# Attention phase: the VectorE row-maximum negation and split is spread over the score units that follow it, and the turn and send slots are rederived from the new schedule

A Trainium2 kernel in raw Bass, reviewed for correctness before it was run.

## The reference

~~~python
import numpy as np
import jax
import jax.numpy as jnp
def _softmax(x, axis=-1):
    return jax.nn.softmax(x, axis=axis)
def _gelu(x):
    return jax.nn.gelu(x, approximate=True)
def _silu(x):
    return jax.nn.silu(x)
def _sigmoid(x):
    return jax.nn.sigmoid(x)
def _layernorm(x, axis=-1, eps=1e-05):
    m = jnp.mean(x, axis=axis, keepdims=True)
    v = jnp.var(x, axis=axis, keepdims=True)
    return (x - m) / jnp.sqrt(v + eps)
def _scatter_add(tgt, idx, src, axis=0):
    return tgt.at[idx].add(src)
def _segment_sum(src, seg, n):
    return jax.ops.segment_sum(src, seg, n)
kernel_name = 'mk_macaron_d1_jaxref_r4_9c28f5'
def setup_inputs(seed: int=0):
    np.random.seed(seed)
    _w = jnp.asarray
    def _L0_attn_setup():
        import jax, jax.numpy as jnp
        import numpy as np
        E = 256
        HID = 256
        H = 16
        D = HID // H
        ROPE_BASE = 10000.0
        def _rope(t):
            S = t.shape[2]
            inv_freq = 1.0 / ROPE_BASE ** (jnp.arange(0, D, 2, dtype=jnp.float32) / D)
            ang = jnp.arange(S, dtype=jnp.float32)[:, None] * inv_freq[None, :]
            cos, sin = (jnp.cos(ang), jnp.sin(ang))
            t1, t2 = (t[..., 0::2], t[..., 1::2])
            r1 = t1 * cos - t2 * sin
            r2 = t1 * sin + t2 * cos
            return jnp.stack([r1, r2], axis=-1).reshape(t.shape).astype(t.dtype)
        key = jax.random.key(seed)
        ks = jax.random.split(key, 7)
        sc_in = 1.0 / np.sqrt(E)
        sc_hid = 1.0 / np.sqrt(HID)
        return {'x': jax.random.normal(ks[0], (2, 512, E), dtype=jnp.float32), 'Wq': jax.random.normal(ks[1], (HID, E), dtype=jnp.float32) * sc_in, 'Wk': jax.random.normal(ks[2], (HID, E), dtype=jnp.float32) * sc_in, 'Wv': jax.random.normal(ks[3], (HID, E), dtype=jnp.float32) * sc_in, 'bv': jax.random.normal(ks[4], (HID,), dtype=jnp.float32) * sc_in, 'Wo': jax.random.normal(ks[5], (E, HID), dtype=jnp.float32) * sc_hid, 'bo': jax.random.normal(ks[6], (E,), dtype=jnp.float32) * sc_hid}
    _L0_attn_in = _L0_attn_setup()
    def _L0_ffn_setup():
        import jax, jax.numpy as jnp
        import numpy as np
        import math
        BETA = 0.9
        THRESHOLD = 1.0
        NUM_STEPS = 5
        ALPHA = 2.0
        @jax.custom_vjp
        def spike_fn(u):
            return (u > 0).astype(u.dtype)
        def _spike_fwd(u):
            return (spike_fn(u), u)
        def _spike_bwd(u, g):
            s = jnp.pi / 2.0 * ALPHA * u
            return (g * (ALPHA / 2.0) / (1.0 + s * s),)
        spike_fn.defvjp(_spike_fwd, _spike_bwd)
        key = jax.random.key(seed)
        k1, k2, k3 = jax.random.split(key, 3)
        n_embd = 256
        x = jax.random.normal(k1, (4, 512, n_embd), dtype=jnp.float32)
        W_fc = jax.random.normal(k2, (4 * n_embd, n_embd), dtype=jnp.float32) / math.sqrt(n_embd)
        W_proj = jax.random.normal(k3, (n_embd, 4 * n_embd), dtype=jnp.float32) / math.sqrt(4 * n_embd)
        return {'x': x, 'W_fc': W_fc, 'W_proj': W_proj}
    _L0_ffn_in = _L0_ffn_setup()
    _d = {'L0_attn_x': _L0_attn_in['x'], 'L0_attn_Wq': _L0_attn_in['Wq'], 'L0_attn_Wk': _L0_attn_in['Wk'], 'L0_attn_Wv': _L0_attn_in['Wv'], 'L0_attn_bv': _L0_attn_in['bv'], 'L0_attn_Wo': _L0_attn_in['Wo'], 'L0_attn_bo': _L0_attn_in['bo'], 'L0_ffn_W_fc': _L0_ffn_in['W_fc'], 'L0_ffn_W_proj': _L0_ffn_in['W_proj']}
    _x0 = _d['L0_attn_x']
    _d['L0_attn_x'] = jax.random.normal(jax.random.fold_in(jax.random.key(seed), 1), (2, 2048, 256), dtype=_x0.dtype)
    del _x0
    return _d
def reference(L0_attn_x, L0_attn_Wq, L0_attn_Wk, L0_attn_Wv, L0_attn_bv, L0_attn_Wo, L0_attn_bo, L0_ffn_W_fc, L0_ffn_W_proj):
    def _L0_attn_ref(x, Wq, Wk, Wv, bv, Wo, bo):
        import jax, jax.numpy as jnp
        import numpy as np
        E = 256
        HID = 256
        H = 16
        D = HID // H
        ROPE_BASE = 10000.0
        def _rope(t):
            S = t.shape[2]
            inv_freq = 1.0 / ROPE_BASE ** (jnp.arange(0, D, 2, dtype=jnp.float32) / D)
            ang = jnp.arange(S, dtype=jnp.float32)[:, None] * inv_freq[None, :]
            cos, sin = (jnp.cos(ang), jnp.sin(ang))
            t1, t2 = (t[..., 0::2], t[..., 1::2])
            r1 = t1 * cos - t2 * sin
            r2 = t1 * sin + t2 * cos
            return jnp.stack([r1, r2], axis=-1).reshape(t.shape).astype(t.dtype)
        B, S, _ = x.shape
        scale = 1.0 / np.sqrt(D)
        q = jnp.einsum('bse,he->bsh', x, Wq).reshape(B, S, H, D).transpose(0, 2, 1, 3)
        k = jnp.einsum('bse,he->bsh', x, Wk).reshape(B, S, H, D).transpose(0, 2, 1, 3)
        v = (jnp.einsum('bse,he->bsh', x, Wv) + bv).reshape(B, S, H, D).transpose(0, 2, 1, 3)
        q = _rope(q)
        k = _rope(k)
        scores = jnp.einsum('bhsd,bhtd->bhst', q, k) * scale
        causal = jnp.triu(jnp.ones((S, S), dtype=bool), k=1)
        scores = jnp.where(causal, -jnp.inf, scores)
        probs = jax.nn.softmax(scores, axis=-1)
        out = jnp.einsum('bhst,bhtd->bhsd', probs, v)
        out = out.transpose(0, 2, 1, 3).reshape(B, S, HID)
        return jnp.einsum('bsh,eh->bse', out, Wo) + bo
    def _L0_ffn_ref(x, W_fc, W_proj):
        import jax, jax.numpy as jnp
        import numpy as np
        import math
        BETA = 0.9
        THRESHOLD = 1.0
        NUM_STEPS = 5
        ALPHA = 2.0
        @jax.custom_vjp
        def spike_fn(u):
            return (u > 0).astype(u.dtype)
        def _spike_fwd(u):
            return (spike_fn(u), u)
        def _spike_bwd(u, g):
            s = jnp.pi / 2.0 * ALPHA * u
            return (g * (ALPHA / 2.0) / (1.0 + s * s),)
        spike_fn.defvjp(_spike_fwd, _spike_bwd)
        h = jnp.square(jax.nn.relu(jnp.einsum('bsd,fd->bsf', x, W_fc)))
        y = jnp.einsum('bsf,df->bsd', h, W_proj)
        def step(mem, _):
            reset = jax.lax.stop_gradient(spike_fn(mem - THRESHOLD))
            mem_new = BETA * mem + y - reset * THRESHOLD
            spk = spike_fn(mem_new - THRESHOLD)
            return (mem_new, spk)
        mem0 = jnp.zeros_like(y)
        _, spks = jax.lax.scan(step, mem0, None, length=NUM_STEPS)
        return jnp.sum(spks, axis=0) / NUM_STEPS
    x = L0_attn_x
    x = x + 0.5 * _L0_ffn_ref(_layernorm(x, axis=-1), L0_ffn_W_fc, L0_ffn_W_proj)
    x = x + _L0_attn_ref(_layernorm(x, axis=-1), L0_attn_Wq, L0_attn_Wk, L0_attn_Wv, L0_attn_bv, L0_attn_Wo, L0_attn_bo)
    x = x + 0.5 * _L0_ffn_ref(_layernorm(x, axis=-1), L0_ffn_W_fc, L0_ffn_W_proj)
    return x
_drawn_inputs = setup_inputs
def setup_inputs(seed=0):
    import zlib
    import numpy as np
    out = dict(_drawn_inputs(seed))
    spreads = {}
    factors = {}
    for name, (base, spread) in spreads.items():
        noise = np.random.default_rng([zlib.crc32(name.encode()), seed]).standard_normal(out[name].shape)
        drawn = base * np.exp(spread * noise) if base else spread * noise
        out[name] = jnp.asarray(drawn.astype(out[name].dtype))
    for name, factor in factors.items():
        out[name] = (out[name] * factor).astype(out[name].dtype)
    return out
~~~

## The kernel before

This version passed the check below.

Parts that the change does not touch are left out, as marked.

~~~python
import concourse.bass as bass
from concourse import mybir
from contextlib import ExitStack
F32 = mybir.dt.float32
F32R = mybir.dt.float32r
BF16 = mybir.dt.bfloat16
ALU = mybir.AluOpType
ACT = mybir.ActivationFunctionType
AX = mybir.AxisListType
P = 128
E = 256
EC = E // P
F = 1024
FC = F // P
B = 2
S = 2048
TOK = B * S
CH = 512
T = CH // P
NC = TOK // CH
H = 16
D = 16
G = 4
NG = H // G
EPS = 1e-5
BETA = 0.9
THRESHOLD = 1.0
STEPS = 5
HB = 3
LAG = 2
QS, KS = (0, 0, 1, 1, 0, 2), (0, 1, 0, 1, 2, 0)
NT = len(QS)
KR = NT * D
KC = KR + 3
NEG = -3.0e38
def ffn_phase(nc, first, src, dst, w, io):
    tag = "a" if first else "c"
    with ExitStack() as ctx:
        def sb(name, shape, dt=F32):
            return ctx.enter_context(nc.sbuf_tensor(f"{name}_{tag}", shape, dt))
        def pb(name, shape, dt=F32):
            return ctx.enter_context(nc.psum_tensor(f"{name}_{tag}", shape, dt))
        def sem(name):
            return ctx.enter_context(nc.semaphore(f"{name}_{tag}"))
        PN = 3 * E if first else E
# ... lines 46 to 62 left out
        if first:
# ... lines 64 to 71 left out
            staged = [rest[:, :, :].rearrange("p t n -> p (t n)"), qk[:, :, :].rearrange("p t n -> p (t n)"),
                      rq[:, 0:3, :].rearrange("p t n -> p (t n)")]
        else:
            ain = sb("ain", [P, T, E])
            xb = sb("xb", [P, T, E])
# ... lines 77 to 88 left out
        if first:
            names += ["mid_" + n for n in norm_steps]
            names += ["res_in", "qk_done", "qk_evac", "v_done", "v_evac", "v_out", "rope_mul", "rope_done",
                      "p0_done", "p1_done", "rest_done", "p2_done", "fill_done", "fill_evac", "qkT_out"]
        else:
            names += ["a_in", "a_T", "a_hi", "a_evac", "o_done", "xb_done", "x2_done", "kept", "res_done"]
        s = {n: sem(n) for n in names}
        passed = [sem("passed_pool"), sem("passed_dve")]
        CONSTS = 16 * (4 if first else 2)
        SP = 3 * (STEPS - 1) + 1
        def rows(ap, c):
            return ap[bass.ds(c * CH, CH), :].rearrange("(t p) e -> p t e", p=P)
        def pipeline(eng, body):
            lo, hi, end = (3, NC - 1, NC + 2) if first else (2, NC - 1, NC + 1)
            def at(it, n):
                body(it, n + 1 < NC, n < NC, 1 <= n <= NC, first and n >= 2)
# ... lines 105 to 112 left out
        def _(sp):
            sp.dma_start(ident[:, :], w["ident"]).then_inc(s["const_in"], 16)
            sp.dma_start(bias[:, :], w["bv" if first else "bo"].partition_broadcast(P)).then_inc(s["const_in"], 16)
            if first:
                for tab, name in ((cosb, "cos"), (sinb, "sin")):
# ... lines 118 to 120 left out
            if not first:
                sp.dma_start(ain[:, :, :], rows(io["attn"], 0)).then_inc(s["a_in"], 16)
            for st, name in zip(staged, ("up", "down", "qkv" if first else "o")):
                m = w[name]
                sp.dma_start(st.rearrange("p (c n) -> p c n", n=m.shape[1]), m.rearrange("(c p) n -> p c n", p=P))\
                  .then_inc(s["w_in"], 16)
            def body(it, pre, ffn, post, tail):
                if pre:
                    if first:
                        sp.wait_ge(s["pre_norm"], it + 1)
                    else:
                        sp.wait_ge(s["xb_done"], it + 1)
                        sp.wait_ge(s["a_T"], it + 1)
# ... lines 134 to 156 left out
        def _(act):
# ... lines 158 to 169 left out
            def body(it, pre, ffn, post, tail):
                j = it - 2
                for f in range(FC):
                    if ffn:
                        n = it * FC + f
                        act.wait_ge(s["up_done"], n + 1)
                        if f >= 2 or post:
                            act.wait_ge(s["sq_done"], n - 1)
                        act.activation(relu[:, f % 2, :], ups[:, f % 2, :], ACT.Relu).then_inc(s["relu_done"], 1)
                        act.wait_ge(s["relu_done"], n + 1)
                        if f >= HB or post:
                            act.wait_ge(s["down_done"], n - HB + 1)
                        act.activation(h_hi[:, f % HB, :], relu[:, f % 2, :], ACT.Square).then_inc(s["hi_done"], 1)
# ... lines 183 to 232 left out
        def _(dve):
# ... lines 234 to 242 left out
            def norm(which, c, x, o, m, l):
# ... lines 244 to 255 left out
                for t in range(T):
                    last = dve.tensor_scalar(o[:, t, :], x[:, t, :], m[:, t, 0:1], l[:, 3, t:t + 1],
                                             ALU.subtract, ALU.mult)
                last.then_inc(s[which + "_norm"], 1)
            def low(which, c, hi, lo):
                dve.wait_ge(s[which + "_hi"], c + 1)
                dve.tensor_tensor(lo[:, :, :], tps[:, :, :], hi[:, :, :].bitcast(F32), ALU.subtract)\
                   .then_inc(s[which + "_evac"], 1)
            def spikes(c, k0, k1):
                for k in range(k0, k1):
                    step, what = (k - 1) // 3, (k - 1) % 3
                    cur, sign, above = (y, 1.0, ALU.is_gt) if step == 0 else (mem[:, (step - 1) % 2], -1.0, ALU.is_lt)
                    cur = cur[:, :, :] if step == 0 else cur
                    if k == 0:
                        dve.wait_ge(s["y_evac"], c + 1)
# ... lines 271 to 274 left out
                    dve.wait_ge(s["spike"], SP * c + k)
                    if what == 0:
                        dve.scalar_tensor_tensor(out=part[:, :, :], in0=cur, scalar=sign * BETA, in1=y[:, :, :],
                                                 op0=ALU.mult, op1=ALU.add).then_inc(s["spike"], 1)
                    elif what == 1:
                        dve.scalar_tensor_tensor(out=mem[:, step % 2], in0=cur, scalar=sign * THRESHOLD,
                                                 in1=part[:, :, :], op0=above, op1=ALU.subtract)\
                           .then_inc(s["spike"], 1)
                    else:
                        dve.scalar_tensor_tensor(out=count[:, :, :], in0=mem[:, step % 2], scalar=-THRESHOLD,
                                                 in1=count[:, :, :], op0=ALU.is_lt, op1=ALU.add)\
                           .then_inc(s["spike"], 1)
            def sum_(c):
                dve.wait_ge(s["count_T"], c + 1)
                if first:
                    dve.wait_ge(s["res_in"], 16 * (c + 1))
                else:
                    dve.wait_ge(s["res_done"], c + 1)
                dve.wait_ge(s["sum_out"], 16 * c)
# ... lines 294 to 303 left out
            def body(it, pre, ffn, post, tail):
                j = it - 2
                for f in range(FC):
                    if ffn:
                        n = it * FC + f
                        dve.wait_ge(s["sq_done"], n + 1)
                        dve.wait_ge(s["hi_done"], n + 1)
                        if f >= HB or post:
                            dve.wait_ge(s["down_done"], n - HB + 1)
                        dve.tensor_tensor(h_lo[:, f % HB, :], hsq[:, f % 2, :], h_hi[:, f % HB, :].bitcast(F32),
                                          ALU.subtract).then_inc(s["lo_done"], 1)
                    if first:
                        if post and f == 2:
# ... lines 317 to 326 left out
                        if tail and f == 4:
                            dve.wait_ge(s["p0_done"], j + 1)
                            dve.tensor_tensor(rest[:, :, :], rq[:, :, :], parts[:, 0, :, :], ALU.subtract)\
                               .then_inc(s["rest_done"], 1)
                        if tail and f == 5:
                            dve.wait_ge(s["p1_done"], j + 1)
                            dve.tensor_tensor(parts[:, 2, :, :], rest[:, :, :], parts[:, 1, :, :], ALU.subtract)\
                               .then_inc(s["p2_done"], 1)
                        if post and f == 6:
                            low("mid", it - 1, mT_hi, mT_lo)
                    else:
                        if post and f < 5:
                            spikes(it - 1, 3 * f, min(3 * f + 3, SP))
# ... lines 340 to 358 left out
            for i, (st, hi, lo) in enumerate(split):
                dve.wait_ge(s["w_hi"], i + 1)
                dve.tensor_tensor(lo, st, hi.bitcast(F32), ALU.subtract).then_inc(s["w_lo"], 1)
            if first:
                dve.wait_ge(s["x_in"], 16)
                norm_stats("pre", 0, xin, stats, mv, ln)
                norm("pre", 0, xin, xn, mv, ln)
            else:
                low("a", 0, mT_hi, mT_lo)
                attn_sum(0)
# ... lines 369 to 373 left out
        def _(pool):
            def rope(j, t):
# ... lines 376 to 378 left out
                def table(tab):
                    return tab[:, bass.ds(T * j + t, 1), :, :].rearrange("p o k i -> p (o k) i").unsqueeze(2)\
                        .broadcast_to([P, 2, H, D // 2])
                for n, (half, tab) in enumerate(((0, cosb), (1, sinb), (0, sinb), (1, cosb))):
# ... lines 383 to 387 left out
                p4 = prod[:, :, :].rearrange("p n (h i) -> p n h i", i=D // 2)
                pool.tensor_tensor(o[:, :, :, 0], p4[:, 0], p4[:, 1], ALU.subtract).then_inc(s["rope_done"], 1)
                pool.tensor_tensor(o[:, :, :, 1], p4[:, 2], p4[:, 3], ALU.add).then_inc(s["rope_done"], 1)
                pool.wait_ge(s["rope_done"], 2 * (T * j + t + 1))
# ... lines 392 to 407 left out
            def body(it, pre, ffn, post, tail):
                for f in range(FC):
                    if ffn:
                        n = it * FC + f
                        pool.wait_ge(s["relu_done"], n + 1)
                        if f >= 2 or post:
                            pool.wait_ge(s["lo_done"], n - 1)
                        pool.tensor_tensor(hsq[:, f % 2, :], relu[:, f % 2, :], relu[:, f % 2, :], ALU.mult)\
# ... lines 416 to 423 left out
            if first:
                pool.wait_ge(s["w_lo"], 3)
            else:
                add_bias(0)
            pipeline(pool, body)
        @block.tensor
        def _(pe):
            def up(it, f, post):
                n = it * FC + f
                if f == 0:
                    pe.wait_ge(s["pre_evac"], it + 1)
                if f >= 2 or post:
                    pe.wait_ge(s["relu_done"], n - 1)
                for i, (wt, x, c) in enumerate([(a, b, c) for c in range(EC) for a, b in
# ... lines 438 to 455 left out
            def count_turn(c, pre):
                pe.wait_ge(s["spike"], SP * (c + 1))
                pe.wait_ge(s["sum_done"], c)
                if first:
                    pe.wait_ge(s["qk_evac"], T * c)
                elif pre:
                    pe.wait_ge(s["x2_done"], c + 3)
                for t in range(T):
# ... lines 464 to 480 left out
            def project(out, t, c0, c1):
                for i, (wt, x, c) in enumerate([(a, b, c) for c in range(EC) for a, b in
                                                ((proj_hi, mT_hi), (proj_hi, mT_lo), (proj_lo, mT_hi))]):
                    last = pe.matmul(out, x[:, c, t * P:(t + 1) * P], wt[:, c, c0:c1],
                                     start=(i == 0), stop=(i == 3 * EC - 1))
                return last
            def attn_turn(c):
                pe.wait_ge(s["a_in"], 16 * (c + 1))
# ... lines 489 to 497 left out
            def body(it, pre, ffn, post, tail):
# ... lines 499 to 518 left out
                if pre:
                    pe.wait_ge(s["pre_norm"], it + 2)
                    if first:
                        pe.wait_ge(s["mid_evac"], it)
                    else:
                        pe.wait_ge(s["a_evac"], it + 2)
                    turn(xn, "pre_T")
# ... lines 526 to 533 left out
                if first and post:
# ... lines 535 to 545 left out
                    for t in range(T):
                        if t < 2:
                            if tail:
                                pe.wait_ge(s["fill_evac"], 6 * j + 5 + t)
                        else:
                            pe.wait_ge(s["qk_evac"], T * m + t - 1)
                        if t == 0:
                            pe.wait_ge(s["sum_done"], it)
                        project(gps[:, t % 2, :], t, 0, 2 * E).then_inc(s["qk_done"], 1)
                elif tail:
                    for k in range(2, 6):
                        fill(j, k)
# ... lines 558 to 566 left out
def attention_phase(nc, w, io):
    with ExitStack() as ctx:
        def sb(name, shape, dt=F32):
            return ctx.enter_context(nc.sbuf_tensor(name, shape, dt))
        def pb(name, shape, dt=F32):
            return ctx.enter_context(nc.psum_tensor(name, shape, dt))
        def sem(name):
            return ctx.enter_context(nc.semaphore(name))
        KB = S // P
        NJ = S // CH
        PAIRS = B * NG // 2
        PBUF = 4
        VW = 32
        qT = [sb(f"qT{p}", [P, NJ, G, CH], BF16) for p in range(2)]
        kT = [sb(f"kT{p}", [P, G, S], BF16) for p in range(2)]
        v_in = [sb(f"v_in{p}", [P, KB, G * D]) for p in range(2)]
        v_w = [sb(f"v_w{p}", [P, KB, G, VW]) for p in range(2)]
        probs = sb("probs", [P, PBUF, G, CH])
        ident, identb = sb("ident_b", [P, P]), sb("identb_b", [P, P], BF16)
        mask, maskb = sb("mask_b", [P, P]), sb("maskb", [P, P], BF16)
        maxes = sb("maxes", [P, G, T, NJ])
        negmax, negrest = sb("negmax", [P, G * T]), sb("negrest", [P, G * T])
        negparts = sb("negparts", [P, P // (G * T), G * T], BF16)
        shiftT = sb("shiftT", [3 * G * T, P], BF16)
        osum = sb("osum", [P, CH])
        denom = sb("denom", [P, T * G])
        att = sb("att", [P, T, G * D])
        s_ps = [pb(f"s_ps{p}", [P, 2, CH]) for p in range(2)]
        m_ps = pb("m_ps", [P, 2, CH])
        o_ps = pb("o_ps", [P, CH])
        t_ps = pb("t_ps", [P, CH])
        const_in, const_ok, ones_ok = sem("const_in_b"), sem("const_ok_b"), sem("ones_ok")
        qk_in = [sem(f"qk_in{p}") for p in range(2)]
        vs_in = [sem(f"vs_in{p}") for p in range(2)]
        v_ready, s_done, exp_done, diag_done, pv_done = (sem(n) for n in (
            "v_ready", "s_done", "exp_done", "diag_done", "pv_done"))
        max_done, max_read, neg_done, neg_step, neg_turned, neg_out, shift_in = (sem(n) for n in (
            "max_done", "max_read", "neg_done", "neg_step", "neg_turned", "neg_out", "shift_in"))
        neg_zero = sem("neg_zero")
        passed = sem("passed_b")
        o_read, o_turned, denom_done, att_done, att_out = (sem(n) for n in (
            "o_read", "o_turned", "denom_done", "att_done", "att_out"))
        def step_no(n, j):
            return NJ * n + j
        def exp_units(n, j, i):
            return 80 * n + 4 * j * (j + 1) + 2 * i
        def key_blocks(n, j, i):
            return 40 * n + 2 * j * (j + 1) + i
        SLOTS = NJ * (NJ + 1) * T // 2
        UNITS = [(j, t, h, k, CH if k < j else P * (t + 1))
                 for j in range(NJ) for t in range(T) for h in range(G) for k in range(j + 1)]
        MAX_FROM, MAX_TO = -18, 21
        def place_units():
            cost = [u[4] + 110 for u in UNITS]
            room = []
            for s in range(MAX_FROM, MAX_TO):
                j, b = [(j, b) for j in range(NJ) for b in range(T * j + T)][s % SLOTS]
                room.append(1 + T - max(0, b - T * j))
            slots, done, full, u = {}, 0, 0, 0
            for s, r in zip(range(MAX_FROM, MAX_TO), room):
                full += r * sum(cost) / sum(room)
                slots[s] = []
                while u < len(UNITS) and (done + cost[u] / 2 <= full):
                    slots[s].append(u)
                    done += cost[u]
                    u += 1
            assert u == len(UNITS)
            return slots
        unit_slots = place_units()
        found = [max(s for s in unit_slots for u in unit_slots[s] if UNITS[u][0] == m) for m in range(NJ)]
        TURN, OUT = 1, 2
        turn_slots = {f + TURN: m for m, f in enumerate(found)}
        out_slots = {f + OUT: m for m, f in enumerate(found)}
        SUM = 3
        sum_slots = [2 * j * (j + 1) + SUM for j in range(NJ)]
        def due(slots, s):
            return [(ahead, slots[x]) for ahead, x in ((0, s), (1, s - SLOTS)) if x in slots]
        def turns_before_sum(j):
            return sum(x <= sum_slots[j] for x in turn_slots) + sum(SLOTS + x <= sum_slots[j] for x in turn_slots)
        def sums_before_turn(m):
            x = found[m] + TURN
            return sum(y < x for y in sum_slots) - sum(y >= x + SLOTS for y in sum_slots) - 1
        LOADS = 16 * NT * (NJ + 1)
        FREE_P, FREE_S, FREE_M = PBUF, 2, 2
        def wait(eng, sem, value):
            if not isinstance(value, int) or value > 0:
                eng.wait_ge(sem, value)
        def preceding(dn, j):
            return (dn, j - 1) if j else (dn - 1, NJ - 1)
        def exists(i, dn):
            return not isinstance(i, int) or 2 * i + dn < B * NG
        def steps(eng, body):
            turn = [(dn, j) for dn in range(2) for j in range(NJ)][2:] + [(2, 0), (2, 1)]
            body(0, 0, 0, False)
            body(0, 0, 1, False)
            with eng.Fori(0, PAIRS - 1) as i:
                for dn, j in turn:
                    body(i, dn, j, False)
            for dn, j in turn[:-2]:
                body(PAIRS - 1, dn, j, (dn, j) == (1, NJ - 1))
        def place(i, dn):
            i, dn = i + dn // 2, dn % 2
            return (i // 2) * S, ((i % 2) * 2 + dn) * (G * D)
        block = ctx.enter_context(nc.Block())
        @block.sync
        def _(sp):
            sp.dma_start(ident[:, :], w["ident"]).then_inc(const_in, 16)
            sp.dma_start(mask[:, :], w["mask"]).then_inc(const_in, 16)
            def load(i, dn, terms):
                tok, row = place(i, dn)
                p = dn % 2
                for m in terms:
                    q, k = (io["qkT"][a, bass.ds(row + first, G * D), bass.ds(tok, S)] for a, first in
                            ((QS[m], 0), (KS[m], E)))
                    for j in range(NJ):
                        sp.dma_start(qT[p][D * m:D * (m + 1), j, :, :],
                                     q[:, j * CH:(j + 1) * CH].rearrange("(h d) t -> d h t", d=D))\
                          .then_inc(qk_in[p], 16)
                    sp.dma_start(kT[p][D * m:D * (m + 1), :, :], k.rearrange("(h d) t -> d h t", d=D))\
                      .then_inc(qk_in[p], 16)
                    if m == 0:
                        sp.dma_start(v_in[p][:, :, :], io["v"][bass.ds(tok, S), bass.ds(row, G * D)]
                                     .rearrange("(k p) n -> p k n", p=P)).then_inc(vs_in[p], 16)
            def shift(i, dn, j):
                n = 2 * i + dn
                sp.wait_ge(neg_out, step_no(n, j) + 1)
                for a in range(3):
                    sp.dma_start(qT[dn % 2][KR + a:KR + a + 1, j, :, :],
                                 shiftT[a * G * T:(a + 1) * G * T, :]).then_inc(shift_in, 16)
            def body(i, dn, j, final):
# ... lines 697 to 702 left out
                for b in range(T * j + T):
                    if b == SUM and (dn, j) != (0, 0):
                        store(i, *preceding(dn, j))
                    for ahead, m in due(out_slots, key_blocks(0, j, b)):
                        if exists(i, dn + ahead):
                            shift(i, dn + ahead, m)
                if final:
                    store(i, dn, j)
# ... lines 711 to 719 left out
            steps(sp, body)
            sp.wait_ge(att_out, 16 * NJ * B * NG)
        @block.gpsimd
        def _(pool):
            for p in range(2):
                pool.memset(kT[p][KR:KC, :, :], 1.0).then_inc(ones_ok, 1)
                pool.wait_ge(ones_ok, 3 * p + 1)
                pool.memset(v_w[p][:, :, :, :], 0.0).then_inc(ones_ok, 1)
                pool.wait_ge(ones_ok, 3 * p + 2)
                pool.memset(v_w[p][:, :, :, D:D + 1], 1.0).then_inc(ones_ok, 1)
                pool.wait_ge(ones_ok, 3 * p + 3)
            def body(i, dn, j, final):
                n = 2 * i + dn
                for a in range(T):
                    pool.wait_ge(exp_done, FREE_S + exp_units(n, j, T * j + a + 1))
                    tile = probs[:, (T * j + a) % PBUF, :, P * a:P * (a + 1)]
                    pool.sem_inc(passed, 1)
                    pool.affine_select(out=tile, in_=tile, compare_op=ALU.is_ge, fill=0.0, base=0,
                                       pattern=[[0, G], [1, P]], channel_multiplier=-1).then_inc(diag_done, 1)
            steps(pool, body)
        @block.scalar
        def _(act):
            act.sem_inc(exp_done, FREE_S)
            act.wait_ge(const_in, 32)
            act.activation(identb[:, :], ident[:, :], ACT.Copy).then_inc(const_ok, 1)
            act.activation(maskb[:, :], mask[:, :], ACT.Copy).then_inc(const_ok, 1)
            def widen(i, dn):
                act.wait_ge(vs_in[dn % 2], 16 * (i + dn // 2 + 1))
                act.activation(v_w[dn % 2][:, :, :, 0:D].rearrange("p k h d -> p (k h) d"),
                               v_in[dn % 2][:, :, :].rearrange("p k (h d) -> p (k h) d", d=D), ACT.Copy)\
                    .then_inc(v_ready, 1)
            def read_sum(i, dn, j):
                n = 2 * i + dn
                act.wait_ge(pv_done, FREE_P + key_blocks(n, j, T * j + T))
                act.wait_ge(o_turned, step_no(n, j))
                act.activation(osum[:, :], o_ps[:, :], ACT.Copy).then_inc(o_read, 1)
            def body(i, dn, j, final):
                n = 2 * i + dn
                for b in range(T * j + T):
                    off = max(0, b - T * j) * P
                    act.wait_ge(pv_done, key_blocks(n, j, b) + 1)
                    for hp in range(2):
                        act.wait_ge(s_done, exp_units(n, j, b) + hp + 1)
                        act.activation(probs[:, b % PBUF, 2 * hp:2 * hp + 2, off:CH], s_ps[hp][:, :, off:CH], ACT.Exp)\
                           .then_inc(exp_done, 1)
                    if b == 1 and (dn, j) != (0, 0):
                        read_sum(i, *preceding(dn, j))
                if j == 1 and exists(i, dn + 1):
                    widen(i, dn + 1)
                if final:
                    read_sum(i, dn, j)
            act.wait_ge(ones_ok, 6)
            widen(0, 0)
            steps(act, body)
        @block.vector
        def _(dve):
            dve.sem_inc(max_read, FREE_M)
            dve.memset(negparts[:, :, :], 0.0).then_inc(neg_zero, 1)
            dve.wait_ge(neg_zero, 1)
            def unit(i, dn, u):
                n = 2 * i + dn
                j, t, h, k, width = UNITS[u]
                dve.wait_ge(max_done, len(UNITS) * n + u + 1)
                dve.tensor_reduce(maxes[:, h, t, k:k + 1], m_ps[:, u % 2, 0:width], AX.X, ALU.max)\
                   .then_inc(max_read, 1)
            def negate(i, dn, j):
                n = 2 * i + dn
                t = step_no(n, j)
                dve.wait_ge(max_read, FREE_M + len(UNITS) * n + 8 * (j + 1) * (j + 2))
                dve.tensor_reduce(negmax[:, :], maxes[:, :, :, 0:j + 1].rearrange("p h t k -> p (h t) k"), AX.X,
                                  ALU.max, negate=True).then_inc(neg_step, 1)
                dve.wait_ge(neg_step, 4 * t + 1)
                wait(dve, neg_turned, t)
                dve.tensor_copy(negparts[:, 0, :], negmax[:, :]).then_inc(neg_step, 1)
                dve.wait_ge(neg_step, 4 * t + 2)
                dve.tensor_tensor(negrest[:, :], negmax[:, :], negparts[:, 0, :], ALU.subtract).then_inc(neg_step, 1)
                dve.wait_ge(neg_step, 4 * t + 3)
                dve.tensor_copy(negparts[:, 1, :], negrest[:, :]).then_inc(neg_step, 1)
                dve.wait_ge(neg_step, 4 * t + 4)
                dve.tensor_tensor(negparts[:, 2, :], negrest[:, :], negparts[:, 1, :], ALU.subtract).then_inc(neg_done, 1)
            def send(i, dn, j):
                t = step_no(2 * i + dn, j)
                dve.wait_ge(neg_turned, t + 1)
                wait(dve, shift_in, 48 * t)
                dve.tensor_copy(shiftT[:, :], t_ps[:, 0:P // 2].bitcast(BF16)[0:3 * G * T, :]).then_inc(neg_out, 1)
            def normalise(i, dn, j):
                n = 2 * i + dn
                t = step_no(n, j)
                dve.wait_ge(o_turned, t + 1)
                sums = t_ps[:, :].rearrange("p (g w) -> p g w", w=VW)
                dve.reciprocal(denom[:, :].unsqueeze(2), sums[:, :, D:D + 1]).then_inc(denom_done, 1)
                dve.wait_ge(denom_done, t + 1)
                dve.wait_ge(att_out, 16 * t)
                dve.tensor_tensor(att[:, :, :].rearrange("p t (h d) -> p (t h) d", d=D), sums[:, :, 0:D],
                                  denom[:, :].unsqueeze(2).broadcast_to([P, T * G, D]), ALU.mult)\
                   .then_inc(att_done, 1)
            def slot(i, dn, x, ahead):
                for u in unit_slots.get(x, []):
                    unit(i, dn + ahead, u)
                    if u + 1 == len(UNITS) or UNITS[u + 1][0] > UNITS[u][0]:
                        negate(i, dn + ahead, UNITS[u][0])
                if x in out_slots:
                    send(i, dn + ahead, out_slots[x])
            def body(i, dn, j, final):
                for b in range(T * j + T):
                    x = key_blocks(0, j, b)
                    slot(i, dn, x, 0)
                    if exists(i, dn + 1):
                        slot(i, dn, x - SLOTS, 1)
                    if b == SUM and (dn, j) != (0, 0):
                        normalise(i, *preceding(dn, j))
                if final:
                    normalise(i, dn, j)
            for x in range(MAX_FROM, 0):
                slot(0, 0, x, 0)
            steps(dve, body)
        @block.tensor
        def _(pe):
            pe.sem_inc(pv_done, FREE_P)
            def find(i, dn, u):
                n = 2 * i + dn
                j, t, h, k, width = UNITS[u]
                if u == 0:
                    pe.wait_ge(qk_in[dn % 2], LOADS * (i + dn // 2 + 1))
                pe.wait_ge(max_read, len(UNITS) * n + u + 1)
                q = qT[dn % 2][0:KR, j, h, t * P:(t + 1) * P]
                mm = pe.matmul(m_ps[:, u % 2, 0:width], q, kT[dn % 2][0:KR, h, k * CH:k * CH + width],
                               start=True, stop=(k < j))
                if k == j:
                    mm = pe.matmul(m_ps[:, u % 2, width - P:width], identb[:, :], maskb[:, :], start=False, stop=True)
                mm.then_inc(max_done, 1)
            def turn_max(i, dn, j):
                n = 2 * i + dn
                wait(pe, att_done, NJ * n + sums_before_turn(j))
                wait(pe, neg_out, step_no(n, j))
                pe.wait_ge(neg_done, step_no(n, j) + 1)
                pe.transpose(t_ps[:, 0:P // 2].bitcast(BF16), negparts[:, :, :].rearrange("p a c -> p (a c)"),
                             identb[:, :]).then_inc(neg_turned, 1)
            def turn_sum(i, dn, j, final=False):
                n = 2 * i + dn
                wait(pe, att_done, step_no(n, j))
                turned = NJ * (n + (j + 1) // NJ) + turns_before_sum((j + 1) % NJ)
                if exists(i, dn + 1):
                    pe.wait_ge(neg_out, turned)
                else:
                    pe.wait_ge(neg_out, min(turned, NJ * B * NG))
                pe.wait_ge(o_read, step_no(n, j) + 1)
                for t in range(T):
                    mm = pe.transpose(t_ps[:, t * P:(t + 1) * P], osum[:, t * P:(t + 1) * P], ident[:, :])
                mm.then_inc(o_turned, 1)
            def scores(i, dn, j, b, hp):
                n = 2 * i + dn
                off = max(0, b - T * j) * P
                if b == 0 and hp == 0:
                    pe.wait_ge(shift_in, 48 * (step_no(n, j) + 1))
                pe.wait_ge(exp_done, exp_units(n, j, b) + hp + 1)
                for h in range(2):
                    mm = pe.matmul(s_ps[hp][:, h, off:CH], kT[dn % 2][0:KC, 2 * hp + h, b * P:(b + 1) * P],
                                   qT[dn % 2][0:KC, j, 2 * hp + h, off:CH], start=True, stop=True)
                mm.then_inc(s_done, 1)
            def products(i, dn, j, b, half):
                n = 2 * i + dn
                off = max(0, b - T * j) * P
                if half == 0 and b == 0:
                    pe.wait_ge(o_read, step_no(n, j))
                    if j == 0:
                        pe.wait_ge(v_ready, n + 1)
                if half == 0 and b < T * j:
                    pe.wait_ge(exp_done, FREE_S + exp_units(n, j, b + 1))
                elif half == 0:
                    pe.wait_ge(diag_done, T * step_no(n, j) + b - T * j + 1)
                cut = CH if b == 0 else max(off, CH // 2)
                start, end = (off, cut) if half == 0 else (cut, CH)
                if start < end:
                    for h in range(G):
# ... lines 895 to 898 left out
            def body(i, dn, j, final):
                last = T * j + T
                for b in range(last):
                    x = key_blocks(0, j, b)
                    aheads = (0, 1) if exists(i, dn + 1) else (0,)
                    units = [(ahead, u) for ahead in aheads for u in unit_slots.get(x - SLOTS * ahead, [])]
                    turns = [(ahead, m) for ahead, m in due(turn_slots, x) if ahead in aheads]
                    def some(quarter):
                        for ahead, u in units[len(units) * quarter // 4:len(units) * (quarter + 1) // 4]:
                            find(i, dn + ahead, u)
                    some(0)
                    scores(i, dn, j, b, 0)
                    some(1)
                    scores(i, dn, j, b, 1)
                    some(2)
                    for ahead, m in turns:
                        turn_max(i, dn + ahead, m)
                    for half in range(2):
                        if b >= 2:
                            products(i, dn, j, b - 2, half)
                        elif (dn, j) != (0, 0):
                            pdn, pj = preceding(dn, j)
                            products(i, pdn, pj, T * pj + T - 2 + b, half)
# ... lines 922 to 925 left out
                if final:
                    for b in (last - 2, last - 1):
                        for half in range(2):
                            products(i, dn, j, b, half)
                    turn_sum(i, dn, j, True)
            pe.wait_ge(const_ok, 2)
            pe.wait_ge(ones_ok, 6)
            for x in range(MAX_FROM, 0):
                for u in unit_slots[x]:
                    find(0, 0, u)
                if x in turn_slots:
                    turn_max(0, 0, turn_slots[x])
            steps(pe, body)
def build(nc, x, w, out):
    x1 = nc.dram_tensor("x1", (TOK, E), F32, kind="Internal").ap()
    v = nc.dram_tensor("v_tok", (TOK, E), F32, kind="Internal").ap()
    qkT = nc.dram_tensor("qkT_parts", (3, 2 * E, TOK), BF16, kind="Internal").ap()
    attn = nc.dram_tensor("attn_tok", (TOK, E), F32, kind="Internal").ap()
    ffn_phase(nc, True, x, x1, w, {"v": v, "qkT": qkT})
    attention_phase(nc, w, {"v": v, "qkT": qkT, "attn": attn})
    ffn_phase(nc, False, x1, out, w, {"attn": attn})
def kernel(L0_attn_x, L0_attn_Wq, L0_attn_Wk, L0_attn_Wv, L0_attn_bv, L0_attn_Wo, L0_attn_bo, L0_ffn_W_fc,
# ... lines 948 to 955 left out
    def table(t):
        return np.tile(np.concatenate([t * scale, t], axis=1).astype(f32), (B, 1))
# ... lines 958 to 969 left out
    }
    arrays = {k: np.ascontiguousarray(a) for k, a in arrays.items()}
    nc = bacc.Bacc("TRN2", target_bir_lowering=False, num_devices=1)
    w = {k: nc.dram_tensor(f"in_{k}", a.shape, F32, kind="ExternalInput").ap() for k, a in arrays.items()}
    out = nc.dram_tensor("out", (TOK, E), F32, kind="ExternalOutput").ap()
    build(nc, w["x"], w, out)
    r = run_bass_kernel_spmd(nc, [{f"in_{k}": a for k, a in arrays.items()}], core_ids=[0])
    return r.results[0]["out"].reshape(B, S, E)
~~~

## The change

Each query step ends its maximum search with five dependent VectorE operations that negate the maxima and split them into three bf16 parts. Run back to back, each one waits for the one before it while the PE's probe matmuls back up behind the two `m_ps` banks. The change builds a static list per slot, `vector_slots`, that places one of these operations after each following unit, so a unit's reduction covers the latency of the chain. `found` becomes the slot of the last negation operation, and the slots for the PE transpose and the VectorE send follow from it.

~~~diff
--- before.py
+++ after.py
@@ -632,9 +632,23 @@
                     u += 1
             assert u == len(UNITS)
             return slots
         unit_slots = place_units()
-        found = [max(s for s in unit_slots for u in unit_slots[s] if UNITS[u][0] == m) for m in range(NJ)]
+        NEG_OPS = 5
+        def vector_items():
+            items, pending = {}, []
+            for s in sorted(unit_slots):
+                items[s] = []
+                for u in unit_slots[s]:
+                    items[s].append(("unit", u))
+                    if u + 1 == len(UNITS) or UNITS[u + 1][0] > UNITS[u][0]:
+                        pending = [(UNITS[u][0], k) for k in range(NEG_OPS)]
+                    if pending:
+                        items[s].append(("negate", pending.pop(0)))
+            items[s] += [("negate", x) for x in pending]
+            return items
+        vector_slots = vector_items()
+        found = [max(s for s in vector_slots if ("negate", (m, NEG_OPS - 1)) in vector_slots[s]) for m in range(NJ)]
         TURN, OUT = 1, 2
         turn_slots = {f + TURN: m for m, f in enumerate(found)}
         out_slots = {f + OUT: m for m, f in enumerate(found)}
         SUM = 3
@@ -781,23 +795,29 @@
                 j, t, h, k, width = UNITS[u]
                 dve.wait_ge(max_done, len(UNITS) * n + u + 1)
                 dve.tensor_reduce(maxes[:, h, t, k:k + 1], m_ps[:, u % 2, 0:width], AX.X, ALU.max)\
                    .then_inc(max_read, 1)
-            def negate(i, dn, j):
+            def negate(i, dn, j, k):
                 n = 2 * i + dn
                 t = step_no(n, j)
-                dve.wait_ge(max_read, FREE_M + len(UNITS) * n + 8 * (j + 1) * (j + 2))
-                dve.tensor_reduce(negmax[:, :], maxes[:, :, :, 0:j + 1].rearrange("p h t k -> p (h t) k"), AX.X,
-                                  ALU.max, negate=True).then_inc(neg_step, 1)
-                dve.wait_ge(neg_step, 4 * t + 1)
-                wait(dve, neg_turned, t)
-                dve.tensor_copy(negparts[:, 0, :], negmax[:, :]).then_inc(neg_step, 1)
-                dve.wait_ge(neg_step, 4 * t + 2)
-                dve.tensor_tensor(negrest[:, :], negmax[:, :], negparts[:, 0, :], ALU.subtract).then_inc(neg_step, 1)
-                dve.wait_ge(neg_step, 4 * t + 3)
-                dve.tensor_copy(negparts[:, 1, :], negrest[:, :]).then_inc(neg_step, 1)
-                dve.wait_ge(neg_step, 4 * t + 4)
-                dve.tensor_tensor(negparts[:, 2, :], negrest[:, :], negparts[:, 1, :], ALU.subtract).then_inc(neg_done, 1)
+                if k == 0:
+                    dve.wait_ge(max_read, FREE_M + len(UNITS) * n + 8 * (j + 1) * (j + 2))
+                    dve.tensor_reduce(negmax[:, :], maxes[:, :, :, 0:j + 1].rearrange("p h t k -> p (h t) k"), AX.X,
+                                      ALU.max, negate=True).then_inc(neg_step, 1)
+                elif k == 1:
+                    dve.wait_ge(neg_step, 4 * t + 1)
+                    wait(dve, neg_turned, t)
+                    dve.tensor_copy(negparts[:, 0, :], negmax[:, :]).then_inc(neg_step, 1)
+                elif k == 2:
+                    dve.wait_ge(neg_step, 4 * t + 2)
+                    dve.tensor_tensor(negrest[:, :], negmax[:, :], negparts[:, 0, :], ALU.subtract).then_inc(neg_step, 1)
+                elif k == 3:
+                    dve.wait_ge(neg_step, 4 * t + 3)
+                    dve.tensor_copy(negparts[:, 1, :], negrest[:, :]).then_inc(neg_step, 1)
+                else:
+                    dve.wait_ge(neg_step, 4 * t + 4)
+                    dve.tensor_tensor(negparts[:, 2, :], negrest[:, :], negparts[:, 1, :], ALU.subtract)\
+                       .then_inc(neg_done, 1)
             def send(i, dn, j):
                 t = step_no(2 * i + dn, j)
                 dve.wait_ge(neg_turned, t + 1)
                 wait(dve, shift_in, 48 * t)
@@ -813,12 +833,13 @@
                 dve.tensor_tensor(att[:, :, :].rearrange("p t (h d) -> p (t h) d", d=D), sums[:, :, 0:D],
                                   denom[:, :].unsqueeze(2).broadcast_to([P, T * G, D]), ALU.mult)\
                    .then_inc(att_done, 1)
             def slot(i, dn, x, ahead):
-                for u in unit_slots.get(x, []):
-                    unit(i, dn + ahead, u)
-                    if u + 1 == len(UNITS) or UNITS[u + 1][0] > UNITS[u][0]:
-                        negate(i, dn + ahead, UNITS[u][0])
+                for kind, what in vector_slots.get(x, []):
+                    if kind == "unit":
+                        unit(i, dn + ahead, what)
+                    else:
+                        negate(i, dn + ahead, *what)
                 if x in out_slots:
                     send(i, dn + ahead, out_slots[x])
             def body(i, dn, j, final):
                 for b in range(T * j + T):
~~~

## The check

The check is the build for the chip, then a run in the instruction-level simulator with its race detector on. The run must end, and the outputs must be finite and agree with the reference within bounds. The ways it can end:

A. it passes
B. a data race: two accesses to the same memory (SBUF, PSUM or DRAM) that nothing orders, a PSUM bank conflict among them
C. a semaphore race: a wait that different increments can meet, or an increment or clear that is not ordered with a wait and can change what the wait sees
D. deadlock or hang: instructions wait on each other for ever, whether the build finds the cycle, the simulator stops, or the run times out
E. NaN or inf turns up in an output or on the way
F. wrong values: finite, but they differ from the reference by more than the check allows
G. a read of memory that was never written or still holds another tile's data, or an access out of bounds
H. the build refuses the kernel: no space, an operand or instruction that the hardware rules do not allow, or a check of the builder such as low-precision accumulation
I. the chip stops the program with an error

## The review, before the run

**List construction.** Steps have 16, 32, 48 and 64 units. Operations k=0..4 of step m follow its last unit and the next four units, so `pending` is always empty before it is refilled. Step 3's remaining four operations go to slot 20. Nothing is lost or repeated, and `neg_step` still rises by four per step.

**Semaphores inside the chain.** Each `neg_step` wait still precedes its reader. `wait(dve, neg_turned, t)` still guards `negparts`, and through `neg_done` it also guards `negrest`. `negmax` is rewritten only after k=3 has seen `neg_step` 4t+3. All safe.

**`maxes`.** The k=0 reduction reads it. The next unit then writes `maxes[:, 0, 0, 0:1]` with no `neg_step` wait between them, which the old code had. This is a write after a read on one in-order engine. RAW and WAW are covered by the `max_read` wait. It is a smaller doubt about the race detector.

**Slots.** This is the part to trust least. `t_ps` serves both the maxima transpose (`turn_max`, read by `send`) and the sum transpose (`turn_sum`, read by `normalise`). A turn runs at found+1 and its send at found+2. Sums run at `sum_slots` = 3, 7, 15, 27. `turns_before_sum` counts every turn with `x <= sum_slots[j]`, and `turn_sum` waits for `neg_out` to reach that count. The corresponding sends must therefore precede `normalise` in VectorE's program order.

**Working out `found`.**
- Step costs are 6880, 16832, 26784 and 36736, total 87232. The rooms sum to 172, so one room is worth 507.16.
- A unit goes to the first slot whose cumulative budget reaches the unit's midpoint.
- Step 0: unit 15 has midpoint 6569, within slot -15's budget of 7607. Unit 19, after which k=4 runs, has midpoint 8481, so it falls in slot -14.
- Step 1: unit 47 has midpoint 23401, slot -8. Unit 51 has 25505, above 25358, so slot -7.
- Step 2: unit 95 has midpoint 50185, slot 5 (budget 52238). Unit 99 has 52362+119 = 52481, so slot 6.
- Step 3 stays at slot 20.

`found` moves from (-15, -8, 5, 20) to (-14, -7, 6, 20). Before, step 2 turned at slot 6 and was sent at slot 7, just ahead of `normalise` there. Now it turns at 7 and is sent at 8, and 7 is a sum slot.

**Trace of head 0, j=1, b=3 (slot 7).**
- `turns_before_sum(1)` counts turns at -13, -6 and 7, giving 3.
- `turn_sum(0, 0, 0)` executes `pe.wait_ge(neg_out, turned)` with turned = 3.
- VectorE has sent only steps 0 and 1, so `neg_out` is 2.
- VectorE runs slot 7's items and finds no entry for 7 in `out_slots`. It then enters `normalise(0, 0, 0)` and blocks on `dve.wait_ge(o_turned, t + 1)`, that is `o_turned` >= 1.
- Only `turn_sum` raises `o_turned`. The third `neg_out` comes from `send` in slot 8, behind the blocked `normalise`.

PE waits for VectorE and VectorE waits for PE. The omitted PE lines that call `turn_sum` cannot break the cycle, because both waits are visible and VectorE's order is fixed. The same collision recurs at slot 27: step 0 of the next head turns at -13+40 = 27 and is sent at 28.

**Other waits.** For step 2, `turn_max` has no positive `att_done` wait at head 0, and `neg_done` reaches 3 in slot 6, so that transpose itself completes. Shift deadlines at slots 4, 12 and 24 are still met by sends at -5, 8 and 22. Arithmetic, shapes and dtypes are unchanged, so values are not the concern.

Chances: A 3%, B 9%, C 2%, D 83%, E 0.5%, F 1%, G 0.5%, H 0.5%, I 0.5%.

Forecast: D

## The result

The version failed with a data race.

~~~text
RaceCondition: Single-core race (core 0)
WRITE(maxes) without proper synchronization with prior op READ(maxes) which is DVE instruction #525, but this WRITE is only synchronized with DVE instructions through #524.
Prior Instruction I-5382 : DVE TensorReduce wait:S[max_read]>=18 out=[dt.float32@negmax_set:[[16, 128], [1, 16]]] in=[dt.float32@maxes_set:[[64, 128], [4, 16], [1, 1]]] op=AluOpType.max axis=AxisListType.X negate=True  update:S[neg_step]++1
Current Instruction I-5384 : DVE TensorReduce wait:S[max_done]>=17 out=[dt.float32@maxes_set:[[64, 128], [1, 1]]] in=[dt.float32@m_ps_set:[[1024, 128], [1, 512]]] op=AluOpType.max axis=AxisListType.X  update:S[max_read]++1
~~~

## The repair

A later version passed the same check. Against the failing version:

~~~diff
--- before.py
+++ after.py
@@ -578,19 +578,19 @@
         PBUF = 4
         VW = 32
         qT = [sb(f"qT{p}", [P, NJ, G, CH], BF16) for p in range(2)]
         kT = [sb(f"kT{p}", [P, G, S], BF16) for p in range(2)]
         v_in = [sb(f"v_in{p}", [P, KB, G * D]) for p in range(2)]
         v_w = [sb(f"v_w{p}", [P, KB, G, VW]) for p in range(2)]
         probs = sb("probs", [P, PBUF, G, CH])
         ident, identb = sb("ident_b", [P, P]), sb("identb_b", [P, P], BF16)
         mask, maskb = sb("mask_b", [P, P]), sb("maskb", [P, P], BF16)
-        maxes = sb("maxes", [P, G, T, NJ])
+        maxes = sb("maxes", [P, 2, G, T, NJ])
         negmax, negrest = sb("negmax", [P, G * T]), sb("negrest", [P, G * T])
         negparts = sb("negparts", [P, P // (G * T), G * T], BF16)
         shiftT = sb("shiftT", [3 * G * T, P], BF16)
         osum = sb("osum", [P, CH])
         denom = sb("denom", [P, T * G])
         att = sb("att", [P, T, G * D])
         s_ps = [pb(f"s_ps{p}", [P, 2, CH]) for p in range(2)]
         m_ps = pb("m_ps", [P, 2, CH])
         o_ps = pb("o_ps", [P, CH])
@@ -642,29 +642,28 @@
                     items[s].append(("unit", u))
                     if u + 1 == len(UNITS) or UNITS[u + 1][0] > UNITS[u][0]:
                         pending = [(UNITS[u][0], k) for k in range(NEG_OPS)]
                     if pending:
                         items[s].append(("negate", pending.pop(0)))
             items[s] += [("negate", x) for x in pending]
             return items
         vector_slots = vector_items()
         found = [max(s for s in vector_slots if ("negate", (m, NEG_OPS - 1)) in vector_slots[s]) for m in range(NJ)]
-        TURN, OUT = 1, 2
-        turn_slots = {f + TURN: m for m, f in enumerate(found)}
-        out_slots = {f + OUT: m for m, f in enumerate(found)}
         SUM = 3
         sum_slots = [2 * j * (j + 1) + SUM for j in range(NJ)]
+        turn_slots = {f + 1: m for m, f in enumerate(found)}
+        out_slots = {x if x % SLOTS in sum_slots else x + 1: m for x, m in turn_slots.items()}
         def due(slots, s):
             return [(ahead, slots[x]) for ahead, x in ((0, s), (1, s - SLOTS)) if x in slots]
         def turns_before_sum(j):
             return sum(x <= sum_slots[j] for x in turn_slots) + sum(SLOTS + x <= sum_slots[j] for x in turn_slots)
         def sums_before_turn(m):
-            x = found[m] + TURN
+            x = found[m] + 1
             return sum(y < x for y in sum_slots) - sum(y >= x + SLOTS for y in sum_slots) - 1
         LOADS = 16 * NT * (NJ + 1)
         FREE_P, FREE_S, FREE_M = PBUF, 2, 2
         def wait(eng, sem, value):
             if not isinstance(value, int) or value > 0:
                 eng.wait_ge(sem, value)
         def preceding(dn, j):
             return (dn, j - 1) if j else (dn - 1, NJ - 1)
         def exists(i, dn):
@@ -788,26 +787,26 @@
         @block.vector
         def _(dve):
             dve.sem_inc(max_read, FREE_M)
             dve.memset(negparts[:, :, :], 0.0).then_inc(neg_zero, 1)
             dve.wait_ge(neg_zero, 1)
             def unit(i, dn, u):
                 n = 2 * i + dn
                 j, t, h, k, width = UNITS[u]
                 dve.wait_ge(max_done, len(UNITS) * n + u + 1)
-                dve.tensor_reduce(maxes[:, h, t, k:k + 1], m_ps[:, u % 2, 0:width], AX.X, ALU.max)\
+                dve.tensor_reduce(maxes[:, j % 2, h, t, k:k + 1], m_ps[:, u % 2, 0:width], AX.X, ALU.max)\
                    .then_inc(max_read, 1)
             def negate(i, dn, j, k):
                 n = 2 * i + dn
                 t = step_no(n, j)
                 if k == 0:
                     dve.wait_ge(max_read, FREE_M + len(UNITS) * n + 8 * (j + 1) * (j + 2))
-                    dve.tensor_reduce(negmax[:, :], maxes[:, :, :, 0:j + 1].rearrange("p h t k -> p (h t) k"), AX.X,
+                    dve.tensor_reduce(negmax[:, :], maxes[:, j % 2, :, :, 0:j + 1].rearrange("p h t k -> p (h t) k"), AX.X,
                                       ALU.max, negate=True).then_inc(neg_step, 1)
                 elif k == 1:
                     dve.wait_ge(neg_step, 4 * t + 1)
                     wait(dve, neg_turned, t)
                     dve.tensor_copy(negparts[:, 0, :], negmax[:, :]).then_inc(neg_step, 1)
                 elif k == 2:
                     dve.wait_ge(neg_step, 4 * t + 2)
                     dve.tensor_tensor(negrest[:, :], negmax[:, :], negparts[:, 0, :], ALU.subtract).then_inc(neg_step, 1)
                 elif k == 3:
~~~

## Which parts matter

Each of these was run through the same check:

- only the part of the repair at lines 587 to 587 (from `maxes = sb("maxes", [P, G, T, NJ])`) of the failing version: was refused by the build ("AssertionError: tensor_reduce output free size mismatch: expected 1 elements per partition for axis=X, but output has 4 elements. Input shape: (128, 128), output shape: (128, 1, 4) /   line 788, in attention_phase: @block.vector /   line 855, in _: slot(0, 0, x, 0)")
- only the part of the repair at lines 797 to 797 (from `dve.tensor_reduce(maxes[:, h, t, k:k + 1], m_ps[:, u % 2, 0:width], AX`) of the failing version: was refused by the build ("IndexError: too many indices for AP: access pattern is 4-dimensional, but 5 were indexed /   line 788, in attention_phase: @block.vector /   line 855, in _: slot(0, 0, x, 0)")
- only the part of the repair at lines 804 to 804 (from `dve.tensor_reduce(negmax[:, :], maxes[:, :, :, 0:j + 1].rearrange("p h`) of the failing version: was refused by the build ("IndexError: too many indices for AP: access pattern is 4-dimensional, but 5 were indexed /   line 788, in attention_phase: @block.vector /   line 855, in _: slot(0, 0, x, 0)")
- the repair without its part at lines 587 to 587 (from `maxes = sb("maxes", [P, G, T, NJ])`) of the failing version: was refused by the build ("IndexError: too many indices for AP: access pattern is 4-dimensional, but 5 were indexed /   line 787, in attention_phase: @block.vector /   line 854, in _: slot(0, 0, x, 0)")
- the repair without its part at lines 651 to 656 (from `TURN, OUT = 1, 2`) of the failing version: deadlocked ("DeadlockException: Deadlock detected! / simulate(): machine quiescent with 8 timeline(s) still parked — deadlock: /   core 0 I-3214: parked on SemWait { wait: SyncWait { sync_type: semaphore, id: 184, ant_name: Some("att_done"), wait_mode: sem_ge_imm, wait_value: Some(1), wait_reg: None }, receive_overhead_ns: 0 }")
- the repair without its part at lines 797 to 797 (from `dve.tensor_reduce(maxes[:, h, t, k:k + 1], m_ps[:, u % 2, 0:width], AX`) of the failing version: was refused by the build ("AssertionError: tensor_reduce output free size mismatch: expected 1 elements per partition for axis=X, but output has 4 elements. Input shape: (128, 128), output shape: (128, 1, 4) /   line 787, in attention_phase: @block.vector /   line 854, in _: slot(0, 0, x, 0)")

## Why

The failing access is a write after a read on `maxes`, both on VectorE, with no wait that covers the read. `maxes` held one set of maxima, `sb("maxes", [P, G, T, NJ])`, shared by all four steps.

The tool's numbers identify the two operations.
- The earlier one waits `max_read` >= 18. That is `FREE_M + len(UNITS) * n + 8 * (j + 1) * (j + 2)` with n = 0 and j = 0: the k = 0 negation of step 0 in head 0. It reads `maxes[:, :, :, 0:j + 1]`, which is column 0 for every h and t.
- The later one waits `max_done` >= 17, which is `u + 1` with u = 16. Step 0 has 16 units, so this is the first unit of step 1, with t, h and k all 0. It writes `maxes[:, 0, 0, 0:1]`, one of the elements just read.

`vector_items` puts these in the order unit 15, `("negate", (0, 0))`, unit 16, `("negate", (0, 1))`. By the cost arithmetic both units lie in slot -15, in the prologue loop `for x in range(MAX_FROM, 0)`.

The read raises only `neg_step`. The first wait on it, `dve.wait_ge(neg_step, 4 * t + 1)`, belongs to k = 1 and now comes after unit 16. The waits in front of unit 16 do not help:
- VectorE's own wait for `max_read` >= 18 covers 16 reductions, units 0 to 15.
- The PE's wait in `find` for u = 16 is `max_read` >= 17, which covers 15 reductions.

So the write is ordered after unit 15's reduction, which by inference is #524, and not after the read, #525. In the version before, all five operations ran before the next unit, so the `neg_step` waits gave that order as a side effect.

The repair's three `maxes` edits remove the fault together: a second half in the allocation, and the index `j % 2` in `unit` and in `negate`. Step 1 now writes half 1 while step 0's maxima are read from half 0. Half 0 is next written by step 2. By then VectorE has passed k = 1 of step 0, which waited for the read to complete. `NJ` is 4, so the halves also alternate across a head boundary. This is a cure and not a silencing: the two accesses no longer share bytes, and the next reuse is ordered. No run shown separates the three edits. Each of the three tried alone, and the repair without the allocation edit or without the edit in `unit`, was refused by the build.

The `out_slots` edit has nothing to do with the race. It cures a second fault that the race hid. The repair without lines 651 to 656 deadlocked.

By the code, `found` for step 2 moves to slot 6, its turn to slot 7 and its send to slot 8. On VectorE, `normalise` at slot 7 comes first and the third `send`, in slot 8, comes after it. On the PE, `turn_sum` waits for `neg_out` >= 3 before its transposes raise `o_turned`. So VectorE waits in `normalise` for the PE's `o_turned`, and the PE waits in `turn_sum` for a `send` that stands behind that `normalise`.

The new `out_slots` puts such a send in the turn's own slot, where `body` calls `slot` before `normalise`. Replacing `TURN` by 1 and moving `SUM` change no value.

The race was reported and not the deadlock, which fits its place in the prologue, well before slot 7.

Not settled: the deadlock report prints one of eight parked timelines, a wait for `att_done` >= 1. That fits, since only `normalise` raises `att_done`, but the cycle itself is read from the code. The slot edit without the `maxes` edits was not run. A `neg_step` wait in front of the next step's first unit, in place of the second half, was not run.

## On a chip

Nothing shown settles whether the race does harm on a chip: the Trainium skill's page "VectorE: DVE Perf Modes" measures stale same-engine reads after writes with no semaphore between them, but not a write overtaking an earlier read; if it happened, a maximum of step 1 would enter step 0's `negmax`. The deadlock behind it is an unsatisfiable set of semaphore waits and would hang a chip too, which rests on the code and on the run without lines 651 to 656.

## The review in hindsight

The review named the cause and chose another letter. It wrote: "The next unit then writes `maxes[:, 0, 0, 0:1]` with no `neg_step` wait between them, which the old code had." That is the reported pair exactly. It then set it aside with "This is a write after a read on one in-order engine", "a smaller doubt about the race detector", and gave B 9%.

The step that went wrong was to let queue order stand as an ordering. A few lines earlier the review had cleared `negmax` because it is "rewritten only after k=3 has seen `neg_step` 4t+3". The same test applied to `maxes` fails. Code that passed also puts waits between dependent operations of one engine, such as `pool.wait_ge(ones_ok, 3 * p + 2)` between two Pool memsets of `v_w`.

The deadlock it worked out was real: the repair without lines 651 to 656 deadlocked. What was missing was the order of the two faults. By the review's own budget, units 15 and 16 both fall in slot -15, in the prologue, while the cycle closes at slot 7, so the race comes first.

## What to carry to other kernels

When a dependent chain is spread out between other work on the same engine, list every buffer the chain reads and find what now orders the next writer after that read, because waits inside the old chain may have ordered it by accident. The race detector here did not take VectorE's program order as an order between this read and the later write. Giving the buffer a second half chosen by step parity takes the next step's writes off the bytes being read; check that the reuse two steps later is behind a wait on the read's completion. When such a change also moves derived slots, check each wait against program order again, and place every fault found in time, since the first one can hide the rest.
